# A change to a kernel

A Trainium2 kernel in raw Bass. Each change is traced through the code before it is run; then its result is given, and at the end why.

## The inputs

The reference program's inputs, by name, type and shape:

~~~text
x: float32 [50000, 128]
src: int32 [25000]
dst: int32 [25000]
L0_gnn_W1: float32 [128, 256]
L0_gnn_b1: float32 [256]
L0_gnn_W2: float32 [256, 128]
L0_gnn_b2: float32 [128]
L1_gnn_W_msg: float32 [128, 128]
L1_gnn_b_msg: float32 [128]
L1_gnn_W_att: float32 [256, 1]
L1_gnn_b_att: float32 [1]
L1_gnn_W_ih: float32 [384, 128]
L1_gnn_b_ih: float32 [384]
L1_gnn_W_hh: float32 [384, 128]
L1_gnn_b_hh: float32 [384]
L1_gnn_gamma: float32 [128]
L1_gnn_beta: float32 [128]
~~~

## The kernel

This version passes the check below. Parts that the changes do not touch are left out, as marked.

~~~python
from contextlib import ExitStack
import concourse.bass as bass
import numpy as np
from concourse import mybir
N = 50000
E = 25000
D = 128
P = 128
J = 4
GN = J * P
NG = -(-N // GN)
NP = NG * GN
NT = NG * J
TAIL = N - (NG - 1) * GN
U = 4
KEPT = 54
FREE = NG - KEPT
PAIRS = 4
OH_SLOTS = 2
ET = -(-E // P)
BATCHES = ET // (2 * PAIRS)
REST = ET // 2 - BATCHES * PAIRS
EP = ET * P
EL = EP + P
DM = D + 2
FAST_COLS = ((0, 172), (172, 170), (342, 170))
W = len(FAST_COLS)
WT = W * NG
WIDE = 2 * P
BACK = max(at - P * w for w, (at, n) in enumerate(FAST_COLS))
NOWHERE = 1000.0
PAD_DST = 65535
SKIP = 1 << 20
SURE = 1e30
LN_EPS = 1e-5
BN_EPS = 1e-5
ALU = mybir.AluOpType
ACT = mybir.ActivationFunctionType
AX_X = mybir.AxisListType.X
# ... lines 40 to 44 left out
    def __init__(self, cols, wide, shifts, parts, landings):
        self.cols = cols
        self.wide, self.shifts, self.parts = wide, shifts, parts
        self.landings = landings
    def gathered(self, n, g):
        per_group = 16 * self.landings
        return g.dma(4, self.landings) + per_group * n * groups_of_slot(g.slot(4), 4)
SLOW = Mode([(P * j, P) for j in range(J)], P, [0] * J, [[(j, 0)] for j in range(J)], 1)
FAST = Mode(FAST_COLS, WIDE, [at - P * w for w, (at, n) in enumerate(FAST_COLS)],
            [[(w, P * (j - w)) for w in (j - 1, j) if 0 <= w < W] for j in range(J)], W)
class Group:
    def __init__(self, i, c, kept=None, unroll=U):
        self.i, self.c, self.unroll = i, c, unroll
        self.index = i * unroll + c
        self.fixed = isinstance(i, int)
        self.kept = self.index >= FREE if self.fixed else kept
    def slot(self, k):
        return self.c % k
    def done(self):
        return self.i * self.unroll + (self.c + 1)
    def freed(self, k):
        return self.i * self.unroll + (self.c + 1 - k)
    def pairs(self):
        return self.i * (self.unroll // 2) + (self.c + 1) // 2
    def dma(self, k, n=1):
        return self.i * (16 * n * (self.unroll // k)) + 16 * n * (self.c // k + 1)
    def dma_freed(self, k, n=1):
        return self.i * (16 * n * (self.unroll // k)) + 16 * n * (self.c // k)
def groups_of_slot(u, k):
    return len(range(u, NG, k))
def wait_all_dmas(eng, slots, n=1, groups=NG):
    for u, sem in enumerate(slots):
        eng.wait_ge(sem, 16 * n * len(range(u, groups, len(slots))))
def wait(eng, sem, value):
    if isinstance(value, int) and value <= 0:
        return
    eng.wait_ge(sem, value)
def in_register(eng, value):
    return value if isinstance(value, int) else eng.to_reg(value)
def run_pass(eng, step, lag, kept_only=False, unroll=U):
    def at(i, u, kept=None):
        def group_of(stage_lag):
            g = Group(i, u - stage_lag, kept, unroll)
            return None if g.fixed and not (FREE if kept_only else 0) <= g.index < NG else g
        return group_of
    first, border, last = -(-(lag + unroll) // unroll), FREE // unroll, NG // unroll
    if not kept_only:
        for t in range(first * unroll):
            step(at(t // unroll, t % unroll))
        with eng.Fori(first, border) as i:
            for u in range(unroll):
                step(at(i, u, False))
    for t in range(border * unroll, (border + first) * unroll):
        step(at(t // unroll, t % unroll))
    with eng.Fori(border + first, last) as i:
        for u in range(unroll):
            step(at(i, u, True))
    for t in range(last * unroll, NG + lag):
        step(at(t // unroll, t % unroll))
def build_gnn(nc, x, src, dst, w1, b1, w2, b2, wmsg, bmsg, watt, batt, wih, bih, whh, bhh, gamma, beta, out):
    ctx = ExitStack()
    with ctx:
        def sb(name, shape, dt=F32):
            return ctx.enter_context(nc.sbuf_tensor(name, shape, dt))
        def sem(name):
            return ctx.enter_context(nc.semaphore(name))
        def sems(name, k):
            return [sem(f"{name}{u}") for u in range(k)]
        XP = nc.dram_tensor("XP", [NG, P, J * D], F32).ap()
        G2 = nc.dram_tensor("G2", [NG, P, J * D], F32).ap()
        MT = nc.dram_tensor("MT", [NG, P, J * DM], F32).ap()
        SUM = nc.dram_tensor("SUM", [NG, P, J * D], F32).ap()
        SUMM = nc.dram_tensor("SUMM", [NG, P, J * DM], F32).ap()
        OWN = nc.dram_tensor("OWN", [NG, P, J * D], F32).ap()
        YT = nc.dram_tensor("YT", [NG, P, GN], F32).ap()
        HT = nc.dram_tensor("HT", [FREE, P, GN], F32).ap()
        HN = nc.dram_tensor("HN", [FREE, P, GN], F32).ap()
        AD = nc.dram_tensor("AD", [NG, J, P], F32).ap()
# ... lines 123 to 127 left out
        def group_of_table(table, g):
            return table[bass.ds(g.index, 1)].rearrange("a p n -> (a p) n")
        bank = [ctx.enter_context(nc.psum_tensor(f"bank{b}", [P, 512], F32)) for b in range(8)]
# ... lines 131 to 133 left out
        after = sb("after", [P, P])
# ... lines 135 to 149 left out
        ROWI = sb("ROWI", [P, WT], I32)
        LOC = sb("LOC", [P, J * NG])
        WD = sb("WD", [P, J * NG])
        DINV = sb("DINV", [P, NT])
        DSQ = sb("DSQ", [P, NT])
        slow_i = sb("slow_i", [P, 1], I32)
        def several(name, n, shape, dt=F32):
            return [sb(f"{name}{u}", shape, dt) for u in range(n)]
# ... lines 158 to 174 left out
        def two(name, shape, dt=F32):
            return [sb(f"{name}{u}", shape, dt) for u in range(2)]
# ... lines 177 to 197 left out
        def kept(g, at=0, n=GN):
            return keep[:, bass.ds((g.index - FREE) * GN + at, n)]
# ... lines 200 to 205 left out
        win_one, win_q, win_run, win_deg = (tile[:, at:at + W * P].rearrange("p (w e) -> p w e", w=W)
                                            for tile in onehot for at in (0, W * P))
        first_steps = ExitStack()
        def early(name, shape, dt=F32):
            return first_steps.enter_context(nc.sbuf_tensor(name, shape, dt))
# ... lines 211 to 214 left out
        bound_c = early("bound_c", [P, W])
        inside_c = early("inside_c", [P, W])
# ... lines 217 to 227 left out
        held = early("held", [P, 1])
        unsorted = early("unsorted", [P, 1])
# ... lines 230 to 240 left out
        win_sf, win_df, win_ok, win_loc, win_wd = (after_hi[:, at * W * P:(at + 1) * W * P].rearrange("p (w e) -> p w e", w=W)
                                                   for at in range(5))
        win_eq = after_hi[:, 5 * W * P:5 * W * P + (W + 1) * P].rearrange("p (w e) -> p w e", w=W + 1)
        first_steps.close()
        pages = several("page", 28, [P, J * DM])[::-1]
        def names(*counts):
            left = iter(pages)
            return [[next(left)[:, 0:GN] for _ in range(n)] for n in counts]
        s_x, s_o = names(4, 4)
        a_x, a_xb, a_s, a_T, a_h0, a_h1, a_g, a_r = names(4, 4, 2, 2, 2, 2, 4, 4)
        n_r, n_z, n_T, n_h, n_a = names(4, 4, 4, 4, 2)
# ... lines 252 to 269 left out
        held_steps = sem("held_steps")
        run_steps = sem("run_steps")
# ... lines 272 to 274 left out
        dchain = sem("dchain")
# ... lines 276 to 283 left out
        n_in, n_yst, n_mst = sems("n_in", 4), sems("n_yst", 4), sems("n_mst", 8)
        n_oh, n_agg, n_zz, n_s6, n_sd, n_dq, n_var, n_root, n_rs, n_yy, n_tr, n_trc, n_mm, n_mc, n_adt, n_ad, n_hn, n_hk = (
            sem("n_" + k) for k in "oh agg zz s6 sd dq var root rs yy tr trc mm mc adt ad hn hk".split())
# ... lines 287 to 293 left out
        W_LOADS = 15
        CONSTS = 14
        ROUND = 16 * FREE // 4
        def general_clear(sp, n, table, width):
            flag = sp.value_load(slow_i[0:1, 0:1], min_val=0, max_val=1)
            with sp.If(flag > 0):
                with sp.Fori(0, NG) as g:
                    sp.dma_start(table[bass.ds(g, 1)].rearrange("a p n -> (a p) n"), zeros[:, 0:J * width])\
                      .then_inc(gen["clear"], 16)
# ... lines 303 to 324 left out
        def general_act(act, n):
            flag = act.value_load(slow_i[0:1, 0:1], min_val=0, max_val=1)
            with act.If(flag > 0):
                q = gen
                with act.Fori(0, ET) as t:
                    act.wait_ge(q["msg"], t + 1)
                    nc.scalar.activation(e_att[:, 1:2], e_att[:, 0:1], ACT.Sigmoid).then_inc(q["att"], 1)
        def general_tensor(pe, n, width):
            flag = pe.value_load(slow_i[0:1, 0:1], min_val=0, max_val=1)
            q = gen
            with pe.If(flag > 0):
                with pe.Fori(0, ET) as t:
                    pe.wait_ge(q["idx"], t + (n * ET + 1))
                    nc.tensor.transpose(bank[5][:, 0:P], e_col[:], ident[:]).then_inc(q["colT"], 1)
                    pe.wait_ge(q["same"], t + (n * ET + 1))
                    nc.tensor.matmul(bank[6][:, 0:width], e_same[:], e_msg[:, 0:width], start=True, stop=True).then_inc(q["prod"], 1)
        def general_vector(dve, n, width, link):
            flag = dve.value_load(slow_i[0:1, 0:1], min_val=0, max_val=1)
            q = gen
            with dve.If(flag > 0):
                with dve.Fori(0, ET) as t:
                    nc.vector.tensor_copy(one_src[:], e_src[:, bass.ds(t, 1)])
                    nc.vector.tensor_copy(one_tab[:], e_dst[:, bass.ds(t, 1)])
                    nc.vector.tensor_copy(one_f[:, 0:1], e_dstf[:, bass.ds(t, 1)])
                    nc.vector.tensor_scalar(e_col[:], ones[:], e_dstf[:, bass.ds(t, 1)], None, ALU.mult).then_inc(q["idx"], 1)
                    dve.wait_ge(q["colT"], t + (n * ET + 1))
                    dve.wait_ge(q["idx"], t + (n * ET + 1))
                    nc.vector.tensor_scalar(e_same[:], bank[5][:, 0:P], one_f[:, 0:1], None, ALU.is_equal).then_inc(q["place"], 1)
                    dve.wait_ge(q["place"], t * 3 + (3 * n * ET + 1))
                    nc.vector.tensor_tensor_reduce(e_junk[:], e_same[:], after[:], 1.0, 0.0, ALU.mult, ALU.add, one_f[:, 1:2])\
                      .then_inc(q["place"], 1)
                    dve.wait_ge(q["place"], t * 3 + (3 * n * ET + 2))
                    nc.vector.scalar_tensor_tensor(one_out[:], one_f[:, 1:2], float(SKIP), e_rowf[:, bass.ds(t, 1)], ALU.mult, ALU.add)\
                      .then_inc(q["place"], 1)
                    dve.wait_ge(q["rows"], t * 16 + (16 * n * ET + 16))
                    dve.wait_ge(q["rows2"], t * 16 + (16 * n * ET + 16))
                    if n == 2:
                        dve.wait_ge(q["attd"], t * 16 + 16)
                        nc.vector.tensor_tensor(e_att[:, 0:1], e_msg[:, D:D + 1], e_tgt[:, D + 1:DM], ALU.add).then_inc(q["msg"], 1)
                        dve.wait_ge(q["msg"], t + 1)
                        dve.wait_ge(q["att"], t + 1)
                        nc.vector.tensor_scalar(e_msg[:, 0:width], e_msg[:, 0:width], e_att[:, 1:2], None, ALU.mult).then_inc(q["same"], 1)
                    else:
                        dve.wait_ge(q["place"], t * 3 + (3 * n * ET + 3))
                        nc.vector.tensor_copy(one_f[:, 1:2], one_f[:, 0:1]).then_inc(q["same"], 1)
                    dve.wait_ge(q["prod"], t + (n * ET + 1))
                    nc.vector.tensor_tensor(e_new[:, 0:width], e_sum[:, 0:width], bank[6][:, 0:width], ALU.add).then_inc(q["total"], 1)
                    dve.wait_ge(q["total"], t + (n * ET + 1))
                    if n == 2:
                        nc.vector.memset(e_new[:, D:D + 1], SURE).then_inc(q["new"], 1)
                    else:
                        nc.vector.memset(one_f[:, 1:2], 0.0).then_inc(q["new"], 1)
                    dve.wait_ge(q["out"], t * 16 + (16 * n * ET + 16))
        @block.sync
        def _(sp):
# ... lines 380 to 392 left out
            with sp.Fori(0, KEPT) as i:
                sp.dma_start(keep[:, bass.ds(i * GN, GN)], x[bass.ds(i + FREE, 1)].rearrange("a p n -> (a p) n")).then_inc(kept_in, 16)
            def scale(group_of):
                if (g := group_of(0)) and not g.kept:
                    k = g.slot(4)
                    wait(sp, s_done, g.freed(4))
                    sp.dma_start(s_x[k], group_of_table(x, g)).then_inc(x_in[k], 16)
                if g := group_of(3):
                    k = g.slot(4)
                    done, half = in_register(sp, g.done()), in_register(sp, g.done() - FREE)
                    wait(sp, s_done, done)
                    if g.kept:
                        wait(sp, s_half, half)
                    sp.dma_start(group_of_table(XP, g), s_o[k]).then_inc(s_st[k], 16)
# ... lines 407 to 410 left out
            def conv(group_of):
                if (g := group_of(0)) and not g.kept:
                    k = g.slot(4)
                    wait(sp, a_xbs, g.freed(4))
                    wait(sp, a_scaled, g.freed(4))
                    sp.dma_start(a_x[k], group_of_table(x, g)).then_inc(x_in[k], 16)
                if g := group_of(6):
                    k = g.slot(4)
                    wait(sp, a_gs, g.done())
                    sp.dma_start(group_of_table(G2, g), a_g[k]).then_inc(a_st[k], 16)
                    wait(sp, a_rs, g.done())
                    sp.dma_start(group_of_table(OWN, g), a_r[k]).then_inc(a_st[k], 16)
# ... lines 423 to 425 left out
            def norm(group_of):
                if g := group_of(0):
                    k = g.slot(4)
                    wait(sp, n_zz, g.freed(4))
                    sp.dma_start(n_r[k], group_of_table(OWN, g)).then_inc(n_in[k], 16)
                if g := group_of(5):
                    k = g.slot(4)
                    wait(sp, n_trc, g.done())
                    sp.dma_start(group_of_table(YT, g), n_T[k]).then_inc(n_yst[k], 16)
                if g := group_of(7):
                    k = g.slot(8)
                    wait(sp, n_mc, g.done())
                    sp.dma_start(group_of_table(MT, g), n_m[k][:]).then_inc(n_mst[k], 16)
                    if not g.kept:
                        wait(sp, n_hk, g.done())
                        sp.dma_start(group_of_table(HN, g), n_h[g.slot(4)]).then_inc(h_st[g.slot(4)], 16)
                if g := group_of(8):
                    k = g.slot(8)
                    wait(sp, n_ad, g.done())
                    sp.dma_start(AD[bass.ds(g.index, 1)].rearrange("a j p -> (a j) p"), ad_row[k]).then_inc(n_mst[k], 16)
            run_pass(sp, norm, 8, unroll=8)
            wait_all_dmas(sp, n_yst)
            wait_all_dmas(sp, n_mst, 2)
            wait_all_dmas(sp, h_st, 1, FREE)
            general_clear(sp, 2, SUMM, DM)
            def gru(group_of):
# ... lines 452 to 468 left out
            run_pass(sp, gru, 7)
            wait_all_dmas(sp, h_st, 2, FREE)
            sp.wait_ge(c_sqs, NG)
            def final(group_of):
                if g := group_of(0):
                    k = g.slot(4)
                    wait(sp, o_tr, g.freed(4))
                    if not g.kept:
                        wait(sp, o_q, g.freed(4))
                        sp.dma_start(o_h[k], group_of_table(HT, g)).then_inc(h_in[k], 16)
                    sp.dma_start(o_y[k], group_of_table(YT, g)).then_inc(o_iny[k], 16)
                if g := group_of(9):
                    k = g.slot(4)
                    wait(sp, o_oo, g.done())
                    sp.dma_start(group_of_table(out, g), o_o[k]).then_inc(o_st[k], 16)
# ... lines 484 to 486 left out
        def _(pool):
            exact = dict(allow_small_or_imprecise_dtypes=True)
            nc.gpsimd.iota(bound_c[:, 0:1], [[0, 1]], base=FAST_COLS[0][0], channel_multiplier=GN, **exact).then_inc(consts, 1)
            nc.gpsimd.iota(bound_c[:, 1:2], [[0, 1]], base=FAST_COLS[1][0], channel_multiplier=GN, **exact).then_inc(consts, 1)
            nc.gpsimd.iota(bound_c[:, 2:3], [[0, 1]], base=FAST_COLS[2][0], channel_multiplier=GN, **exact).then_inc(consts, 1)
            nc.gpsimd.iota(bound_r[:, 0, :], [[GN, NG]], base=FAST_COLS[0][0], channel_multiplier=0, **exact).then_inc(consts, 1)
            nc.gpsimd.iota(bound_r[:, 1, :], [[GN, NG]], base=FAST_COLS[1][0], channel_multiplier=0, **exact).then_inc(consts, 1)
# ... lines 494 to 497 left out
            nc.gpsimd.iota(part_n[:], [[0, 1]], base=0, channel_multiplier=1, **exact).then_inc(consts, 1)
            nc.gpsimd.memset(win_one[:], 1.0).then_inc(consts, 1)
            for w, (at, n) in enumerate(FAST_COLS):
                last = nc.gpsimd.memset(inside_c[:, w:w + 1], float(n))
# ... lines 502 to 517 left out
            def gathers(n, rows, sums, width, used_rows):
# ... lines 519 to 532 left out
                with pool.If(flag > 0):
                    for index in range(NG):
# ... lines 535 to 537 left out
                        nc.gpsimd.dma_start(gath[k][:, :, 0:width],
                                            sums[index].rearrange("p (j d) -> p j d", d=width)).then_inc(landed[k], 16)
                    for u in range(4):
                        pool.wait_ge(landed[u], 16 * SLOW.landings * (n + 1) * groups_of_slot(u, 4))
# ... lines 542 to 549 left out
            wait_all_dmas(pool, n_yst)
            wait_all_dmas(pool, n_mst, 2)
            general_pool(pool, 2, mt_rows, summ_rows, DM)
            pool.wait_ge(n_agg, NG)
            gathers(2, mt_rows, SUMM, DM, c_agg)
        @block.scalar
        def _(act):
            act.wait_ge(w_loaded, 16 * W_LOADS)
            act.wait_ge(deg_plus, 1)
            nc.scalar.activation(root[:], deg[:], ACT.Sqrt).then_inc(rooted, 1)
            act.wait_ge(dinv_ready, 1)
            act.wait_ge(kept_in, 16 * KEPT)
            def scale(group_of):
                if g := group_of(0):
                    k = g.slot(4)
                    if g.fixed and g.index == FREE:
                        act.wait_ge(run_steps, 1)
                        nc.scalar.activation(win_q[0:NG], win_deg[0:NG], ACT.Sqrt).then_inc(run_steps, 1)
                    wait(act, s_done, g.freed(4))
                    if g.kept:
                        wait(act, s_half, g.freed(4) - FREE)
                    nc.scalar.activation(scl[k][:], DINV[:, bass.ds(g.index * J, J)], ACT.Copy).then_inc(s_dd, 1)
                    if not g.kept:
                        wait(act, x_in[k], g.dma(4))
                    wait(act, s_st[k], g.dma_freed(4))
                    wait(act, s_dd, g.done())
                    for j in range(3 if g.kept else 0, J):
                        own = slice(j * D, (j + 1) * D)
                        last = nc.scalar.activation(s_o[k][:, own], kept(g, j * D, D) if g.kept else s_x[k][:, own],
                                                    ACT.Copy, scale=scl[k][:, j:j + 1])
                    last.then_inc(s_done, 1)
            run_pass(act, scale, 0)
            wait_all_dmas(act, s_st)
            def conv(group_of):
# ... lines 584 to 595 left out
                if g := group_of(0):
                    k = g.slot(2)
                    if not g.kept:
                        wait(act, x_in[g.slot(4)], g.dma(4) + ROUND)
                    wait(act, a_agg, g.freed(2))
                    for j in range(J):
# ... lines 602 to 607 left out
            def norm(group_of):
                if g := group_of(2):
                    k = g.slot(4)
                    wait(act, n_var, g.done())
                    nc.scalar.activation(st_q[k][:], st_v[k][:], ACT.Sqrt, bias=eps_sb[:, 0:1], scale=1.0 / D).then_inc(n_root, 1)
                if g := group_of(3):
                    k = g.slot(4)
                    wait(act, n_rs, g.done())
                    wait(act, n_mst[g.slot(8)], g.dma_freed(8, 2))
                    for j in range(J):
                        last = nc.scalar.activation(n_m[g.slot(8)][:, j * DM:j * DM + D], n_z[k][:, j * D:(j + 1) * D], ACT.Identity,
                                                    bias=st_m[k][:, j:j + 1], scale=st_r[k][:, j:j + 1])
                    last.then_inc(n_yy, 1)
                if g := group_of(4):
                    k = g.slot(4)
                    wait(act, n_tr, g.done())
                    wait(act, n_yst[k], g.dma_freed(4))
                    wait(act, n_mm, g.freed(4))
                    nc.scalar.activation(n_T[k], bank[2 + g.slot(2)][:], ACT.Copy).then_inc(n_trc, 1)
                if g := group_of(6):
                    k = g.slot(4)
                    wait(act, n_hn, g.done())
                    if not g.kept:
                        wait(act, h_st[k], g.dma_freed(4))
                    nc.scalar.activation(kept(g) if g.kept else n_h[k], bank[6 + g.slot(2)][:], ACT.Copy).then_inc(n_hk, 1)
                if g := group_of(7):
                    k = g.slot(4)
                    wait(act, n_adt, g.done())
                    wait(act, n_mst[g.slot(8)], g.dma_freed(8, 2))
                    nc.scalar.activation(ad_row[g.slot(8)], bank[5][0:J, 0:P], ACT.Copy).then_inc(n_ad, 1)
            run_pass(act, norm, 7, unroll=8)
            wait_all_dmas(act, n_yst)
            wait_all_dmas(act, n_mst, 2)
            wait_all_dmas(act, h_st, 1, FREE)
            general_act(act, 2)
            def gru(group_of, mode):
# ... lines 644 to 662 left out
                if g := group_of(0):
                    k = g.slot(4)
                    wait(act, c_ina[k], g.dma(4))
                    wait(act, landed[k], mode.gathered(2, g))
                    wait(act, c_oh, g.freed(2))
# ... lines 668 to 671 left out
                if g := group_of(5):
# ... lines 673 to 676 left out
                    nc.scalar.activation(c_sq[:, 0:n], kept(g, 0, n) if g.kept else c_h[k], ACT.Square,
                                         accum_out=hsq[:, bass.ds(g.index, 1)]).then_inc(c_sqs, 1)
            act.wait_ge(bn_ok, 1)
            flag = act.value_load(slow_i[0:1, 0:1], min_val=0, max_val=1)
# ... lines 681 to 686 left out
            act.wait_ge(c_hh, NG)
            wait_all_dmas(act, h_st, 2, FREE)
            def final(group_of):
                if (g := group_of(3)) and g.c % 2:
# ... lines 691 to 704 left out
        def _(dve):
            count = [0]
            def link(ins):
                count[0] += 1
                ins.then_inc(dchain, 1)
                dve.wait_ge(dchain, count[0])
# ... lines 711 to 715 left out
            dve.wait_ge(consts, 6)
            nc.vector.tensor_scalar(ended[:], bound_r[:], last_f[:, 0:1], None, ALU.is_gt).then_inc(coarse, 1)
            nc.vector.tensor_scalar(hi_i[:], dst_e[:], 7, None, ALU.logical_shift_right)
            link(nc.vector.tensor_scalar(lo_i[:], dst_e[:], P - 1, None, ALU.bitwise_and))
# ... lines 720 to 722 left out
            def one_hots(n):
                slot, at, pairs = n % OH_SLOTS, n * PAIRS, PAIRS if n < BATCHES else REST
                wait(dve, oh_used, n + 1 - OH_SLOTS)
                def one_hot_pairs(made, parts, width):
                    return nc.vector.tensor_tensor(made[:, slot, 0:pairs], col_h[:, 0:width, :].unsqueeze(1).to_broadcast([P, pairs, width, 2]),
                                                   parts[:, at:at + pairs, :].unsqueeze(2).to_broadcast([P, pairs, width, 2]), ALU.is_equal)
                one_hot_pairs(oh_lo, lo_f, P)
                one_hot_pairs(oh_hi, hi_f, NT).then_inc(oh_ready, 1)
# ... lines 731 to 733 left out
            nc.vector.tensor_scalar(coarse_f[q], bank[1][q, 0:W], float(P - 1), None, ALU.min)
            nc.vector.tensor_scalar(coarse_i[q], bank[1][q, 0:W], float(P - 1), None, ALU.min).then_inc(coarse, 1)
            one_hots(1)
            one_hots(2)
# ... lines 738 to 745 left out
            dve.wait_ge(oh_used, BATCHES + 1)
            nc.vector.tensor_scalar(deg[:], bank[0][:, 0:NT], 1.0, None, ALU.add).then_inc(deg_plus, 1)
            dve.wait_ge(rooted, 1)
            dve.wait_ge(deg_plus, 1)
# ... lines 750 to 753 left out
            nc.vector.tensor_tensor(DINV[:], DINV[:], t_a[:], ALU.mult).then_inc(dinv_ready, 1)
            dve.wait_ge(dinv_ready, 1)
            nc.vector.tensor_tensor(DSQ[:], DINV[:], DINV[:], ALU.mult)
            dve.wait_ge(windows, 16 * 2 * W)
            def table_row(to, of, tmp):
                link(nc.vector.tensor_scalar(to, of, P - 1, 2, ALU.bitwise_and, ALU.logical_shift_left))
                link(nc.vector.tensor_scalar(tmp, of, 7, J - 1, ALU.logical_shift_right, ALU.bitwise_and))
                link(nc.vector.tensor_tensor(to, to, tmp, ALU.bitwise_or))
                link(nc.vector.tensor_scalar(tmp, of, 9, 9, ALU.logical_shift_right, ALU.logical_shift_left))
                link(nc.vector.tensor_tensor(to, to, tmp, ALU.bitwise_or))
            def per_window(col):
                return col[q].unsqueeze(2).to_broadcast([NG, W, P])
            def in_one_row(t, first, last):
                return t[q].rearrange("p w e -> p (w e)")[:, first:last]
            link(nc.vector.tensor_copy(win_df[q], win_dst[q]))
            link(nc.vector.tensor_tensor(win_loc[q], win_df[q], per_window(bound_c), ALU.subtract))
            link(nc.vector.tensor_tensor(win_ok[q], win_loc[q], per_window(inside_c), ALU.is_lt))
            link(nc.vector.scalar_tensor_tensor(win_ok[q], win_loc[q], 0.0, win_ok[q], ALU.is_ge, ALU.mult))
            link(nc.vector.tensor_tensor(win_q[q, :, 0:P - 1], win_df[q, :, 0:P - 1], win_df[q, :, 1:P], ALU.is_gt))
            link(nc.vector.memset(win_q[q, :, P - 1:P], 0.0))
            nc.vector.tensor_reduce(unsorted[q], in_one_row(win_q, 0, W * P), AX_X, ALU.add)
            link(nc.vector.tensor_reduce(held[q], in_one_row(win_ok, 0, W * P), AX_X, ALU.add))
            nc.vector.tensor_tensor(held[q], held[q], unsorted[q], ALU.subtract).then_inc(held_steps, 1)
            link(nc.vector.tensor_tensor(in_one_row(win_eq, 1, W * P), in_one_row(win_df, 1, W * P), in_one_row(win_df, 0, W * P - 1),
                                         ALU.is_equal))
            link(nc.vector.memset(win_eq[q, :, 0:1], 0.0))
            link(nc.vector.tensor_tensor_scan(in_one_row(win_run, 0, W * P), in_one_row(win_eq, 0, W * P), in_one_row(win_one, 0, W * P),
                                              0.0, ALU.mult, ALU.add))
            link(nc.vector.tensor_tensor_scan(in_one_row(win_deg, 0, W * P)[:, ::-1], in_one_row(win_eq, 1, W * P + 1)[:, ::-1],
                                              in_one_row(win_run, 0, W * P)[:, ::-1], 0.0, ALU.mult, ALU.max))
            nc.vector.tensor_scalar(win_deg[q], win_deg[q], 1.0, None, ALU.add).then_inc(run_steps, 1)
            link(nc.vector.scalar_tensor_tensor(win_loc[q], win_loc[q], NOWHERE, win_ok[q], ALU.add, ALU.mult))
            link(nc.vector.tensor_scalar(win_loc[q], win_loc[q], -NOWHERE, None, ALU.add))
            table_row(win_t[q], win_src[q], win_u[q])
            link(nc.vector.tensor_copy(win_sf[q], win_t[q]))
            link(nc.vector.scalar_tensor_tensor(win_sf[q], win_ok[q], -float(SKIP), win_sf[q], ALU.mult, ALU.add))
            nc.vector.tensor_scalar(win_sf[q], win_sf[q], float(SKIP), None, ALU.add).then_inc(windows_f, 1)
            dve.wait_ge(held_steps, 2)
            nc.vector.tensor_scalar(slow_i[:], bank[5][:, 0:1], float(E), None, ALU.not_equal)
            dve.wait_ge(w_loaded, 16 * W_LOADS)
            nc.vector.tensor_tensor(brz_sb[:], bih_sb[:, 0:2], bhh_sb[:, 0:2], ALU.add).then_inc(bn_ok, 1)
            dve.wait_ge(fold_steps, 1)
            nc.vector.scalar_tensor_tensor(whh_sb[:], bank[6][:, 0:3 * D], -1.0 / D, whh_sb[:], ALU.mult, ALU.add)
            nc.vector.scalar_tensor_tensor(watt_sb[:], bank[7][:, D:D + 2], -1.0 / D, watt_sb[:], ALU.mult, ALU.add)
            link(nc.vector.scalar_tensor_tensor(wa_sb[:], bank[7][:, 0:D], -1.0 / D, wm_sb[:], ALU.mult, ALU.add))
            nc.vector.scalar_tensor_tensor(wa_sb[:], bm_row[:], 1.0 / D, wa_sb[:], ALU.mult, ALU.add).then_inc(fold_steps, 1)
            dve.wait_ge(windows_T, 1)
            nc.vector.tensor_copy(ROWI[:], bank[3][:, 0:WT])
            nc.vector.tensor_copy(LOC[:, 0:WT], bank[4][:, 0:WT])
            dve.wait_ge(fold_steps, 3)
            nc.vector.tensor_copy(waT_sb[:], bank[1][:, 0:D]).then_inc(fold_steps, 1)
            dve.wait_ge(fold_steps, 5)
            nc.vector.tensor_copy(wc_sb[:], bank[6][:, 0:3 * D]).then_inc(fold_steps, 1)
            table_row(e_src[:], src_e[:], hi_i[:])
            table_row(e_dst[:], dst_e[:], hi_i[:])
            nc.vector.tensor_copy(e_rowf[:], e_dst[:])
            link(nc.vector.tensor_copy(e_dstf[:], dst_e[:]))
            for rows in (*gath, zeros, e_msg, e_sum, e_tgt):
                nc.vector.memset(rows[:], 0.0)
            nc.vector.memset(e_att[:], 0.0).then_inc(ready, 1)
            def edge_weights():
                dve.wait_ge(run_steps, 2)
                link(nc.vector.reciprocal(win_wd[q], win_q[q]))
                link(nc.vector.tensor_tensor(win_run[q], win_wd[q], win_wd[q], ALU.mult))
                link(nc.vector.tensor_tensor(win_run[q], win_run[q], win_deg[q], ALU.mult))
                link(nc.vector.tensor_scalar(win_run[q], win_run[q], -0.5, 1.5, ALU.mult, ALU.add))
                nc.vector.tensor_tensor(win_wd[q], win_wd[q], win_run[q], ALU.mult).then_inc(run_steps, 1)
                dve.wait_ge(run_steps, 4)
                link(nc.vector.tensor_copy(WD[:, 0:WT], bank[7][:, 0:WT]))
            def scale(group_of):
                if g := group_of(0):
                    k = g.slot(4)
                    if g.fixed and g.index == FREE + 2:
                        edge_weights()
                    wait(dve, s_dd, g.done())
                    wait(dve, s_st[k], g.dma_freed(4))
                    for j in range(3):
                        last = nc.vector.tensor_scalar(s_o[k][:, j * D:(j + 1) * D], kept(g, j * D, D),
                                                       scl[k][:, j:j + 1], None, ALU.mult)
                    last.then_inc(s_half, 1)
            dve.wait_ge(kept_in, 16 * KEPT)
            run_pass(dve, scale, 0, kept_only=True)
            flag = dve.value_load(slow_i[0:1, 0:1], min_val=0, max_val=1)
            with dve.If(flag > 0):
                nc.vector.tensor_copy(LOC[:], part_n[:, 0:1].to_broadcast([P, J * NG])).then_inc(gen["tables"], 1)
                nc.vector.tensor_copy(WD[:].rearrange("p (j g) -> p j g", j=J), DINV[:].rearrange("p (g j) -> p j g", j=J))\
                  .then_inc(gen["tables"], 1)
                dve.wait_ge(gen["tables"], 2)
            general_vector(dve, 0, D, link)
            wait_all_dmas(dve, s_st)
            row_b2 = b2_row[:].unsqueeze(1).to_broadcast([P, J, D])
            def by_tile(rows):
                return rows.rearrange("p (j d) -> p j d", j=J)
            def both_ways(step, lag, unroll=U):
                flag = dve.value_load(slow_i[0:1, 0:1], min_val=0, max_val=1)
                with dve.If(flag < 1):
                    run_pass(dve, lambda group_of: step(group_of, FAST), lag, unroll=unroll)
                with dve.If(flag > 0):
                    run_pass(dve, lambda group_of: step(group_of, SLOW), lag, unroll=unroll)
            def column(table, g, w):
                return table[:, bass.ds(g.index + w * NG, 1)]
            def conv(group_of, mode):
# ... lines 856 to 868 left out
                if g := group_of(1):
                    k = g.slot(4)
                    if not g.kept:
                        wait(dve, x_in[k], g.dma(4) + ROUND)
                    wait(dve, a_rs, g.freed(4))
                    nc.vector.tensor_tensor(by_tile(a_xb[k]), by_tile(kept(g) if g.kept else a_x[k]), row_b2, ALU.add).then_inc(a_xbs, 1)
                if g := group_of(4):
                    k = g.slot(4)
                    wait(dve, a_xbs, g.done())
                    wait(dve, a_gs, g.done())
                    for j in range(J):
                        own = slice(j * D, (j + 1) * D)
                        last = nc.vector.scalar_tensor_tensor(a_r[k][:, own], a_g[k][:, own], DINV[:, bass.ds(g.index * J + j, 1)],
                                                              a_xb[k][:, own], ALU.mult, ALU.add)
                    last.then_inc(a_rs, 1)
            both_ways(conv, 4)
            general_vector(dve, 1, D, link)
            wait_all_dmas(dve, a_st, 2)
            def norm(group_of, mode):
                if g := group_of(1):
                    k = g.slot(4)
                    wait(dve, n_in[k], g.dma(4))
                    wait(dve, n_agg, g.done())
                    wait(dve, n_yy, g.freed(4))
                    nc.vector.tensor_tensor(n_z[k], bank[g.slot(2)][:], n_r[k], ALU.add).then_inc(n_zz, 1)
                if g := group_of(0):
                    wait(dve, n_agg, g.freed(2))
                    for w, shift in enumerate(mode.shifts):
                        last = nc.vector.tensor_scalar(onehot[g.slot(2)][:, w * mode.wide:(w + 1) * mode.wide],
                                                       iota_b[:, BACK - shift:BACK - shift + mode.wide],
                                                       column(LOC, g, w), column(WD, g, w), ALU.is_equal, ALU.mult)
                    last.then_inc(n_oh, 1)
                if g := group_of(6):
                    k = g.slot(4)
                    wait(dve, n_mm, g.done())
                    nc.vector.tensor_tensor(by_tile(n_m[g.slot(8)][:])[:, :, D:DM], bank[4][:, 0:2 * J].rearrange("p (j a) -> p j a", j=J),
                                            batt_sb[:].unsqueeze(1).to_broadcast([P, J, 2]), ALU.add).then_inc(n_mc, 1)
                if g := group_of(1):
                    k = g.slot(4)
                    wait(dve, n_zz, g.done())
                    row_stats(g, lambda j: n_z[k][:, j * D:(j + 1) * D], n_s6, n_yy)
                normaliser(group_of(1), group_of(2), n_s6, n_sd, n_root, n_dq, n_var, n_rs)
            def row_stats(g, rows_of, s6, used):
                k = g.slot(4)
                wait(dve, used, g.freed(4))
                for j in range(J):
                    last = nc.vector.bn_stats(st6[k][:, j, :], rows_of(j))
                last.then_inc(s6, 1)
            def normaliser(g, e, s6, sd, rooted_, dq, var, rs):
# ... lines 918 to 922 left out
                if g:
                    k = g.slot(4)
                    wait(dve, s6, g.done())
                    part = [st6[k][:, :, n:n + 1].rearrange("p j a -> p (j a)") for n in range(6)]
                    nc.vector.tensor_tensor(st_d[k][:], part[1], part[4], ALU.subtract).then_inc(sd, 1)
                    nc.vector.tensor_tensor(st_s[k][:], part[1], part[4], ALU.add)
                    nc.vector.tensor_tensor(st_v[k][:], part[2], part[5], ALU.add)
# ... lines 930 to 942 left out
            wait_all_dmas(dve, n_mst, 2)
            wait_all_dmas(dve, h_st, 1, FREE)
            dve.wait_ge(n_hk, NG)
            def gru(group_of, mode):
# ... lines 947 to 954 left out
                if g := group_of(3):
                    k = g.slot(2)
                    wait(dve, c_rs, g.done())
                    if not g.kept:
                        wait(dve, h_in[g.slot(4)], g.dma(4))
                    nc.vector.scalar_tensor_tensor(c_t[k], kept(g) if g.kept else c_hn[g.slot(4)], bhh_sb[:, 2:3], c_r[k],
                                                   ALU.add, ALU.mult).then_inc(c_t1, 1)
# ... lines 962 to 964 left out
                if g := group_of(4):
                    k = g.slot(2)
                    wait(dve, c_ns, g.done())
                    nc.vector.scalar_tensor_tensor(c_r[k], c_y[g.slot(4)], -1.0, c_t[k], ALU.add, ALU.subtract).then_inc(c_ds, 1)
                    wait(dve, c_ds, g.done())
                    wait(dve, c_zs, g.done())
# ... lines 971 to 979 left out
                    nc.vector.scalar_tensor_tensor(h, c_r[k][:, 0:n], 1.0, c_t[k][:, 0:n], ALU.mult, ALU.add,
                                                   accum_out=hsum[:, bass.ds(g.index, 1)]).then_inc(c_hh, 1)
            both_ways(gru, 4)
            dve.wait_ge(c_sqs, NG)
# ... lines 984 to 988 left out
            link(nc.vector.scalar_tensor_tensor(bn[:, 4:5], bn[:, 1:2], 1.0 / N, bn[:, 4:5], ALU.mult, ALU.subtract))
            nc.vector.tensor_scalar(bn[:, 2:3], bn[:, 4:5], 0.0, None, ALU.max).then_inc(bn_v, 1)
            dve.wait_ge(bn_r, 1)
            link(nc.vector.reciprocal(bn[:, 4:5], bn[:, 3:4]))
            link(nc.vector.tensor_tensor(bn[:, 5:6], gb_sb[:, 0:1], bn[:, 4:5], ALU.mult))
            link(nc.vector.tensor_tensor(bn[:, 7:8], bn[:, 5:6], bn[:, 0:1], ALU.mult))
            link(nc.vector.tensor_tensor(bn[:, 6:7], gb_sb[:, 1:2], bn[:, 7:8], ALU.subtract))
            wait_all_dmas(dve, h_st, 2, FREE)
            def final(group_of):
                if g := group_of(0):
                    k = g.slot(4)
                    if not g.kept:
                        wait(dve, h_in[k], g.dma(4) + ROUND)
                    wait(dve, o_tr, g.freed(4))
                    nc.vector.tensor_scalar(o_t[k], kept(g) if g.kept else o_h[k], bn[:, 5:6], bn[:, 6:7],
# ... lines 1004 to 1016 left out
                if e:
                    k = e.slot(8) // 2
                    wait(dve, o_root, e.pairs())
                    nc.vector.reciprocal(p_r[k][:], p_q[k][:]).then_inc(o_dq, 1)
                if g:
                    k = g.slot(8) // 2
                    wait(dve, o_s6, g.done())
                    wait(dve, o_oo, g.freed(8))
                    part = [pst6[k][:, :, n:n + 1].rearrange("p j a -> p (j a)") for n in range(6)]
                    nc.vector.tensor_tensor(p_d[k][:], part[1], part[4], ALU.subtract).then_inc(o_sd, 1)
                    nc.vector.tensor_tensor(p_s[k][:], part[1], part[4], ALU.add)
                    nc.vector.tensor_tensor(p_v[k][:], part[2], part[5], ALU.add)
# ... lines 1029 to 1040 left out
        def _(pe):
# ... lines 1042 to 1058 left out
            nc.tensor.matmul(bank[7][:, D:D + 2], ones[:], watt_sb[:], start=True, stop=True).then_inc(fold_steps, 1)
            pe.wait_ge(held_steps, 1)
            nc.tensor.matmul(bank[5][:, 0:1], ones[0:NG, :], held[0:NG, :], start=True, stop=True).then_inc(held_steps, 1)
            pe.wait_ge(windows_f, 1)
            for win, b in ((win_sf, 3), (win_loc, 4)):
# ... lines 1064 to 1069 left out
            nc.tensor.matmul(bank[6][:, 0:3 * D], waT_sb[:], wih_sb[:], start=True, stop=True).then_inc(fold_steps, 1)
            pe.wait_ge(run_steps, 3)
            for w in range(W):
                last = nc.tensor.transpose(bank[7][:, w * NG:(w + 1) * NG], win_wd[0:NG, w, :], ident[0:NG, 0:NG])
            last.then_inc(run_steps, 1)
            pe.wait_ge(fold_steps, 6)
            pe.wait_ge(ready, 1)
            general_tensor(pe, 0, D)
            def both_ways(step, lag, unroll=U):
                flag = pe.value_load(slow_i[0:1, 0:1], min_val=0, max_val=1)
                with pe.If(flag < 1):
                    run_pass(pe, lambda group_of: step(group_of, FAST), lag, unroll=unroll)
                with pe.If(flag > 0):
                    run_pass(pe, lambda group_of: step(group_of, SLOW), lag, unroll=unroll)
# ... lines 1084 to 1116 left out
            def norm(group_of, mode):
                if g := group_of(0):
                    k = g.slot(2)
                    wait(pe, n_zz, g.freed(2))
                    wait(pe, n_oh, g.done())
                    wait(pe, landed[g.slot(4)], mode.gathered(1, g))
                    for j, parts in enumerate(mode.parts):
                        for i, (w, at) in enumerate(parts):
                            first = w * mode.wide + at
                            last = nc.tensor.matmul(bank[k][:, j * D:(j + 1) * D], onehot[k][:, first:first + P],
                                                    gath[g.slot(4)][:, w, 0:D], start=(i == 0), stop=(i == len(parts) - 1))
                    last.then_inc(n_agg, 1)
                if g := group_of(3):
                    k = g.slot(2)
                    wait(pe, n_yy, g.done())
                    wait(pe, n_trc, g.freed(2))
                    for j in range(J):
                        last = nc.tensor.transpose(bank[2 + k][:, j * P:(j + 1) * P], n_m[g.slot(8)][:, j * DM:j * DM + D], ident[:])
                    last.then_inc(n_tr, 1)
                if g := group_of(7):
                    wait(pe, n_mc, g.done())
                    wait(pe, n_ad, g.done() - 1)
                    nc.tensor.matmul(bank[5][0:J, 0:P], n_m[g.slot(8)][:].rearrange("p (j d) -> p j d", d=DM)[:, :, D + 1:DM]
                                     .rearrange("p j a -> p (j a)"), ident[:], start=True, stop=True).then_inc(n_adt, 1)
                if g := group_of(5):
                    y = n_T[g.slot(4)]
                    wait(pe, n_trc, g.done())
                    wait(pe, n_hk, g.freed(2))
                    nc.tensor.matmul(bank[6 + g.slot(2)][:], whh_sb[:, 2 * D:3 * D], y, start=True, stop=True).then_inc(n_hn, 1)
                    wait(pe, n_mc, g.done() - 1)
                    for j in range(J):
                        last = nc.tensor.matmul(bank[4][:, 2 * j:2 * j + 2], y[:, j * P:(j + 1) * P], watt_sb[:], start=True, stop=True)
                    last.then_inc(n_mm, 1)
# ... lines 1150 to 1195 left out
_INS = ["x", "src", "dst", "W1", "b1", "W2", "b2", "W_msg", "b_msg", "W_att", "b_att", "W_ih", "b_ih", "W_hh", "b_hh", "gamma", "beta"]
def kernel(**inputs):
# ... lines 1198 to 1205 left out
    def columns(v):
        return np.ascontiguousarray(v.reshape(-1, P).T)
# ... lines 1208 to 1215 left out
    args = [nc.dram_tensor(f"in_{k}", arrays[k].shape, mybir.dt.from_np(arrays[k].dtype), kind="ExternalInput").ap() for k in _INS]
    result = nc.dram_tensor("out_y", [NG, P, J * D], F32, kind="ExternalOutput").ap()
# ... lines 1218 to 1222 left out
~~~

## The check

Each version is built for the chip and then run in the instruction-level simulator with its race detector on. The run must end, and the outputs must be finite and agree with the reference within bounds. A version can fail by a data race, a semaphore race, a deadlock, NaN or inf, wrong values, a read of memory that it has not written, or a refusal by the build. The simulator fills memory that was never written with NaN and refuses most reads of bytes that still belong to an earlier tile. The race detector takes semaphore waits and drains, with what follows from them, as order. Queue order serves between TensorE's matmuls and transposes, except in the row-tile case below; on another engine it does not order a compute instruction's write after an earlier compute instruction's read, whatever the distance. It also counts as data races, when nothing orders them, two engines on one PSUM bank and 32-partition quadrant, reads included; two matmuls from different row tiles of one tiling mode into one bank and quadrant; and two Pool instructions in which different Q7 cores both read or both write the same 16 partitions, the cores being counted from each operand's start partition. A wait on an engine's compute instruction covers its earlier compute instructions. Most reads of SBUF or PSUM bytes last written under another tensor's name are refused, padding included.

## Change 1, to the kernel above

~~~diff
--- before.py
+++ after.py
@@ -562,7 +562,7 @@
             def scale(group_of):
                 if g := group_of(0):
                     k = g.slot(4)
-                    if g.fixed and g.index == FREE:
+                    if g.fixed and g.index == U - 1:
                         act.wait_ge(run_steps, 1)
                         nc.scalar.activation(win_q[0:NG], win_deg[0:NG], ACT.Sqrt).then_inc(run_steps, 1)
                     wait(act, s_done, g.freed(4))
@@ -766,6 +766,14 @@
             def in_one_row(t, first, last):
                 return t[q].rearrange("p w e -> p (w e)")[:, first:last]
             link(nc.vector.tensor_copy(win_df[q], win_dst[q]))
+            link(nc.vector.tensor_tensor(in_one_row(win_eq, 1, W * P), in_one_row(win_df, 1, W * P), in_one_row(win_df, 0, W * P - 1),
+                                         ALU.is_equal))
+            link(nc.vector.memset(win_eq[q, :, 0:1], 0.0))
+            link(nc.vector.tensor_tensor_scan(in_one_row(win_run, 0, W * P), in_one_row(win_eq, 0, W * P), in_one_row(win_one, 0, W * P),
+                                              0.0, ALU.mult, ALU.add))
+            link(nc.vector.tensor_tensor_scan(in_one_row(win_deg, 0, W * P)[:, ::-1], in_one_row(win_eq, 1, W * P + 1)[:, ::-1],
+                                              in_one_row(win_run, 0, W * P)[:, ::-1], 0.0, ALU.mult, ALU.max))
+            nc.vector.tensor_scalar(win_deg[q], win_deg[q], 1.0, None, ALU.add).then_inc(run_steps, 1)
             link(nc.vector.tensor_tensor(win_loc[q], win_df[q], per_window(bound_c), ALU.subtract))
             link(nc.vector.tensor_tensor(win_ok[q], win_loc[q], per_window(inside_c), ALU.is_lt))
             link(nc.vector.scalar_tensor_tensor(win_ok[q], win_loc[q], 0.0, win_ok[q], ALU.is_ge, ALU.mult))
@@ -774,14 +782,6 @@
             nc.vector.tensor_reduce(unsorted[q], in_one_row(win_q, 0, W * P), AX_X, ALU.add)
             link(nc.vector.tensor_reduce(held[q], in_one_row(win_ok, 0, W * P), AX_X, ALU.add))
             nc.vector.tensor_tensor(held[q], held[q], unsorted[q], ALU.subtract).then_inc(held_steps, 1)
-            link(nc.vector.tensor_tensor(in_one_row(win_eq, 1, W * P), in_one_row(win_df, 1, W * P), in_one_row(win_df, 0, W * P - 1),
-                                         ALU.is_equal))
-            link(nc.vector.memset(win_eq[q, :, 0:1], 0.0))
-            link(nc.vector.tensor_tensor_scan(in_one_row(win_run, 0, W * P), in_one_row(win_eq, 0, W * P), in_one_row(win_one, 0, W * P),
-                                              0.0, ALU.mult, ALU.add))
-            link(nc.vector.tensor_tensor_scan(in_one_row(win_deg, 0, W * P)[:, ::-1], in_one_row(win_eq, 1, W * P + 1)[:, ::-1],
-                                              in_one_row(win_run, 0, W * P)[:, ::-1], 0.0, ALU.mult, ALU.max))
-            nc.vector.tensor_scalar(win_deg[q], win_deg[q], 1.0, None, ALU.add).then_inc(run_steps, 1)
             link(nc.vector.scalar_tensor_tensor(win_loc[q], win_loc[q], NOWHERE, win_ok[q], ALU.add, ALU.mult))
             link(nc.vector.tensor_scalar(win_loc[q], win_loc[q], -NOWHERE, None, ALU.add))
             table_row(win_t[q], win_src[q], win_u[q])
@@ -811,26 +811,23 @@
             for rows in (*gath, zeros, e_msg, e_sum, e_tgt):
                 nc.vector.memset(rows[:], 0.0)
             nc.vector.memset(e_att[:], 0.0).then_inc(ready, 1)
-            def edge_weights():
-                dve.wait_ge(run_steps, 2)
-                link(nc.vector.reciprocal(win_wd[q], win_q[q]))
-                link(nc.vector.tensor_tensor(win_run[q], win_wd[q], win_wd[q], ALU.mult))
-                link(nc.vector.tensor_tensor(win_run[q], win_run[q], win_deg[q], ALU.mult))
-                link(nc.vector.tensor_scalar(win_run[q], win_run[q], -0.5, 1.5, ALU.mult, ALU.add))
-                nc.vector.tensor_tensor(win_wd[q], win_wd[q], win_run[q], ALU.mult).then_inc(run_steps, 1)
-                dve.wait_ge(run_steps, 4)
-                link(nc.vector.tensor_copy(WD[:, 0:WT], bank[7][:, 0:WT]))
             def scale(group_of):
                 if g := group_of(0):
                     k = g.slot(4)
-                    if g.fixed and g.index == FREE + 2:
-                        edge_weights()
                     wait(dve, s_dd, g.done())
                     wait(dve, s_st[k], g.dma_freed(4))
                     for j in range(3):
                         last = nc.vector.tensor_scalar(s_o[k][:, j * D:(j + 1) * D], kept(g, j * D, D),
                                                        scl[k][:, j:j + 1], None, ALU.mult)
                     last.then_inc(s_half, 1)
+            dve.wait_ge(run_steps, 2)
+            link(nc.vector.reciprocal(win_wd[q], win_q[q]))
+            link(nc.vector.tensor_tensor(win_run[q], win_wd[q], win_wd[q], ALU.mult))
+            link(nc.vector.tensor_tensor(win_run[q], win_run[q], win_deg[q], ALU.mult))
+            link(nc.vector.tensor_scalar(win_run[q], win_run[q], -0.5, 1.5, ALU.mult, ALU.add))
+            nc.vector.tensor_tensor(win_wd[q], win_wd[q], win_run[q], ALU.mult).then_inc(run_steps, 1)
+            dve.wait_ge(run_steps, 4)
+            link(nc.vector.tensor_copy(WD[:, 0:WT], bank[7][:, 0:WT]))
             dve.wait_ge(kept_in, 16 * KEPT)
             run_pass(dve, scale, 0, kept_only=True)
             flag = dve.value_load(slow_i[0:1, 0:1], min_val=0, max_val=1)
@@ -885,12 +882,6 @@
             general_vector(dve, 1, D, link)
             wait_all_dmas(dve, a_st, 2)
             def norm(group_of, mode):
-                if g := group_of(1):
-                    k = g.slot(4)
-                    wait(dve, n_in[k], g.dma(4))
-                    wait(dve, n_agg, g.done())
-                    wait(dve, n_yy, g.freed(4))
-                    nc.vector.tensor_tensor(n_z[k], bank[g.slot(2)][:], n_r[k], ALU.add).then_inc(n_zz, 1)
                 if g := group_of(0):
                     wait(dve, n_agg, g.freed(2))
                     for w, shift in enumerate(mode.shifts):
@@ -898,6 +889,12 @@
                                                        iota_b[:, BACK - shift:BACK - shift + mode.wide],
                                                        column(LOC, g, w), column(WD, g, w), ALU.is_equal, ALU.mult)
                     last.then_inc(n_oh, 1)
+                if g := group_of(1):
+                    k = g.slot(4)
+                    wait(dve, n_in[k], g.dma(4))
+                    wait(dve, n_agg, g.done())
+                    wait(dve, n_yy, g.freed(4))
+                    nc.vector.tensor_tensor(n_z[k], bank[g.slot(2)][:], n_r[k], ALU.add).then_inc(n_zz, 1)
                 if g := group_of(6):
                     k = g.slot(4)
                     wait(dve, n_mm, g.done())
~~~

### Trace

1. The diff, hunk by hunk.
- Hunk 1: ScalarE's `activation(win_q[0:NG], win_deg[0:NG], ACT.Sqrt)` moves from group `FREE` (44) to group `U - 1` (3). It touches `win_q`, `win_deg` and `run_steps`.
- Hunks 2 and 3: the VectorE block `win_eq`, `win_run`, `win_deg` with `.then_inc(run_steps, 1)` moves ahead of the `win_loc`/`win_ok`/`win_q`/`unsorted`/`held` block. It touches `dchain`, `run_steps` and `held_steps`.
- Hunk 4: the body of `edge_weights` leaves VectorE's `scale` pass (group `FREE + 2`) and runs before `wait_ge(kept_in, ...)`. It touches `win_wd`, `win_q`, `win_run`, `win_deg`, `bank[7]`, `WD` and `run_steps` 2 to 4.
- Hunks 5 and 6: in VectorE's `norm`, the `n_z` add (lag 1, `n_zz`, `bank[0..1]`) moves behind the one-hot build (lag 0, `n_oh`, `onehot`).

2. Numbers. NG = ceil(50000/512) = 98, FREE = 98 − 54 = 44, W = 3. For `run_pass(act, scale, 0)`, first = ceil(4/4) = 1, so t = 0..3 are unrolled with an integer `i`. At t = 3, `Group(0, 3)` is fixed with index 3 = `U - 1`. The Sqrt is still emitted exactly once, after groups 0, 1 and 2.

3. Are the `run_steps` counts still in one order?
- Value 1 comes from VectorE's `tensor_scalar(win_deg[q], win_deg[q], 1.0, None, ALU.add)`.
- Value 2 comes from ScalarE's Sqrt, behind `act.wait_ge(run_steps, 1)`.
- Value 3 comes from the last VectorE `win_wd` multiply, behind `dve.wait_ge(run_steps, 2)`.
- Value 4 comes from TensorE's transposes into `bank[7]`, behind `pe.wait_ge(run_steps, 3)`.

Each increment sits behind a wait for the value before it, so each wait has one increment that meets it. The semaphore itself is sound.

4. What does value 1 now cover? By the check's rule, a wait on an engine's compute instruction covers its earlier compute instructions. In the old order the increment stood after these three lines:
- `link(tensor_tensor(win_q[q, :, 0:P - 1], win_df[...], win_df[...], ALU.is_gt))`
- `link(memset(win_q[q, :, P - 1:P], 0.0))`
- `tensor_reduce(unsorted[q], in_one_row(win_q, 0, W * P), AX_X, ALU.add)`

`win_q` served first as scratch for the sortedness test and then as the Sqrt's output. `act.wait_ge(run_steps, 1)` ordered the second use after the first. In the new order the increment comes before all three lines. Value 1 covers the `win_df` copy, `win_eq`, the two scans and the `win_deg` add, and no access to `win_q`.

5. Do the bytes overlap? `win_q` is the view `tile[:, W*P:2*W*P]` of the first `onehot` tile, columns 384 to 767. `per_window` broadcasts `col[q]` to `[NG, W, P]`, so `q` spans NG partitions, the same count as the `win_q[0:NG]` that the Sqrt writes. The Sqrt writes all 3 × 128 columns. VectorE writes columns 0..126 of each window, then column 127, then reads all 384. The two engines touch the same tensor and the same bytes.

6. Does another ScalarE wait order the Sqrt against those three VectorE instructions? The printed waits ahead of the Sqrt are these:
- `w_loaded` and `kept_in` are DMA semaphores. The `kept_in` loop on the sync queue shows no wait, and lines 380 to 392 before it are left out.
- `deg_plus` and `dinv_ready` are incremented by VectorE before `dve.wait_ge(windows, 16 * 2 * W)`, so before any window work.
- For groups 0..2, `s_done` waits `g.freed(4)` = −3, −2, −1 and is skipped; for group 3 it is 0 and comes after the Sqrt anyway.
- `x_in[k]` waits 16, for sync-queue loads whose printed wait is `s_done` alone.
- `s_st[k]` waits `dma_freed(4)` = 0 and is skipped.
- `s_dd` is ScalarE's own semaphore.

`held_steps`, `windows_f`, `bn_ok` and `dchain` are incremented after the `win_q` accesses, and ScalarE's printed stream waits on none of them before group 3. In the other direction, VectorE first waits for the Sqrt at `dve.wait_ge(run_steps, 2)`, far behind the `is_gt` line. Its `link` waits are on its own `dchain`. The Trainium skill ("Trainium Architecture — The Big Picture") states that the engines run in parallel and synchronize only through semaphores. The Sqrt's write of `win_q` is therefore unordered against VectorE's two writes and its `tensor_reduce` read of the same bytes. This is a data race in SBUF.

7. What would follow in values? If the Sqrt lands before the `is_gt`, `reciprocal(win_wd[q], win_q[q])` reads zeros and ones, which gives inf. If it lands between the memset and the reduce, `unsorted` is non-zero and `slow_i` flips to the slow path. Both lie downstream of the unordered pair.

8. The moved scan block's own inputs. `win_df` is written by the linked copy directly before it. `win_one` comes from the GpSimd memset counted on `consts`; VectorE's printed wait is `consts, 6`, and any later one is in left-out lines, so this order cannot be settled from the printed lines. The unlinked `win_deg` add is now followed by `tensor_tensor(win_loc, win_df, bound_c)`, which touches neither `win_deg` nor `win_run`. VectorE's next read of `win_deg` is behind `run_steps` 2, which follows from value 1. The unlinked `held` subtract is now followed by a `win_loc` update, whose earlier reader, the `win_ok` instruction, was linked.

9. Can hunk 4 deadlock? VectorE now waits for `run_steps` 2 before its kept pass. ScalarE reaches group 3 with the waits of step 6, and `s_half` is waited only for kept groups, from index 44. TensorE reaches `pe.wait_ge(run_steps, 3)` after `fold_steps` 5, and VectorE gives `windows_f` and its `fold_steps` increments before the new position. `ready` is incremented just ahead of the moved block. No cycle forms among the printed lines. TensorE's writes to `bank[7]` follow value 3, which covers VectorE's earlier reads of `bank[7][:, 0:D]` and `bank[7][:, D:D + 2]`. The `WD` copy follows value 4.

10. Hunks 5 and 6, at step t. The one-hot build for group t waits `n_agg` ≥ t − 1, that is TensorE's groups up to t − 2. Then the `n_z` add for group t − 1 waits `n_agg` ≥ t.
- t = 0: the wait is −1 and is skipped, and no lag-1 group exists.
- t = 2: the build into `onehot[0]` needs `n_agg` ≥ 1, which covers TensorE's read for group 0. TensorE's group 1 needs `n_oh` ≥ 2 (step 1) and `n_zz` ≥ 0.
- t = 50: TensorE's group 49 needs `n_zz` ≥ 48, given by group 47 at step 48, and `n_oh` ≥ 50, given at step 49.
- t = 98: only the lag-1 stage runs, for group 97, with `n_agg` ≥ 98.

Every wait is met by an earlier step, and `wait(dve, n_agg, g.freed(2))` protects the `onehot` slot. `row_stats` still waits `n_zz` at `g.done()`.

11. Weighing. No tensor, operand or shape is new, so the build has nothing new to refuse. The `run_steps` chain, the hoisted weight block and the `norm` swap close on printed waits. The fault of steps 4 to 6 does not close: the increment that releases ScalarE's write of `win_q` now precedes VectorE's scratch use of `win_q`, with no printed wait either way. That lack of order holds on every schedule and arises in the set-up phase, ahead of any inf from step 7. The forecast is a data race on `win_q`.

Verdict before the run: it fails with a data race (chance of passing: 4 in 100).

### Result

The version failed with a data race.

~~~text
RaceCondition: Single-core race (core 0)
WRITE(onehot0) without proper synchronization with prior op WRITE(onehot0) which is Activation instruction #17, but this WRITE is only synchronized with Activation instructions through #1.
Prior Instruction I-4332 : ACT Activation wait:S[run_steps]>=1 out=[dt.float32@onehot0_set+384:[[768, 98], [1, 384]]] in=[dt.float32@onehot1_set+384:[[768, 98], [1, 384]], 0, 1, 0] func=ActivationFunctionType.Sqrt  update:S[run_steps]++1
Current Instruction I-8472 : DVE TensorTensor wait:S[dchain]>=20 out=[dt.float32@onehot0_set+384:[[768, 98], [128, 3], [1, 127]]] in=[dt.float32@oh_hi_set+384:[[3136, 98], [128, 3], [1, 127]], dt.float32@oh_hi_set+385:[[3136, 98], [128, 3], [1, 127]]] op=AluOpType.is_gt  update:S[dchain]++1
~~~

## Trying a fix

Steps 4 to 6 found this: I-4332 is ScalarE's Sqrt writing `win_q` (`onehot0_set+384`) behind `run_steps` 1; I-8472 is VectorE's `is_gt`, with `dchain` 20. Value 1 must cover the `unsorted` reduce, so that instruction takes over the increment.

~~~diff
--- before.py
+++ after.py
@@ -774,5 +774,5 @@
             link(nc.vector.tensor_tensor_scan(in_one_row(win_deg, 0, W * P)[:, ::-1], in_one_row(win_eq, 1, W * P + 1)[:, ::-1],
                                               in_one_row(win_run, 0, W * P)[:, ::-1], 0.0, ALU.mult, ALU.max))
-            nc.vector.tensor_scalar(win_deg[q], win_deg[q], 1.0, None, ALU.add).then_inc(run_steps, 1)
+            nc.vector.tensor_scalar(win_deg[q], win_deg[q], 1.0, None, ALU.add)
             link(nc.vector.tensor_tensor(win_loc[q], win_df[q], per_window(bound_c), ALU.subtract))
             link(nc.vector.tensor_tensor(win_ok[q], win_loc[q], per_window(inside_c), ALU.is_lt))
@@ -780,5 +780,5 @@
             link(nc.vector.tensor_tensor(win_q[q, :, 0:P - 1], win_df[q, :, 0:P - 1], win_df[q, :, 1:P], ALU.is_gt))
             link(nc.vector.memset(win_q[q, :, P - 1:P], 0.0))
-            nc.vector.tensor_reduce(unsorted[q], in_one_row(win_q, 0, W * P), AX_X, ALU.add)
+            nc.vector.tensor_reduce(unsorted[q], in_one_row(win_q, 0, W * P), AX_X, ALU.add).then_inc(run_steps, 1)
             link(nc.vector.tensor_reduce(held[q], in_one_row(win_ok, 0, W * P), AX_X, ALU.add))
             nc.vector.tensor_tensor(held[q], held[q], unsorted[q], ALU.subtract).then_inc(held_steps, 1)
~~~

Value 1 now covers both `win_q` scratch writes, the reduce's read and the earlier `win_deg` add. `run_steps` keeps four increments, and VectorE reaches the reduce without waiting for the Sqrt, so no cycle arises. The scans and the Sqrt stay early. The remaining risk is a fault hidden by this one, in the hoisted weight block or the `norm` swap; left-out lines such as those of `conv` bear on it, but the printed waits make one unlikely. Chance of passing: 90 in 100.

The patched version passed the check.

The pass confirms that the unordered pair is gone, and no second fault showed; the patched version was not run on a chip. The patch cures the fault: value 1 now follows VectorE's last scratch use of `win_q`. It gives up the overlap of the Sqrt with the sortedness test and with the `win_loc` and `win_ok` instructions ahead of it. Moving the three test lines ahead of the scans would serve too, since they read only `win_df` and their own output. The hoisted weight block and the `norm` swap were not tested alone.

## Why change 1 failed

The deciding rule is the check's: a wait on an engine's compute instruction covers its earlier compute instructions, and none that follow it. In the passing kernel the `win_deg` add, which carried the increment, stood behind the sortedness test, so `act.wait_ge(run_steps, 1)` protected `win_q`.

A chip would be exposed too, since only semaphores order the two engines. With the Sqrt first, the test overwrites the roots (not run).

The trace in hindsight. Step 4 decided it, and steps 5 and 6 hold on the shared bytes and the missing wait. Step 6 rested partly on left-out sync lines; the message shows that they gave no order. Its list is wrong on one point: `dchain` is also incremented before the `win_q` accesses, though ScalarE's printed stream does not wait on it. Step 10 is false in "t = 98: only the lag-1 stage runs": `group_of(6)` (group 92) and the normaliser's `group_of(2)` (group 96) run as well, and only the lag-0 build is absent. Step 8's doubt over `win_one` is settled for the checker, as the patched version keeps the scans in the new place. It also keeps the hoisted weight block and the `norm` swap of steps 9 and 10. Step 7's inf was not run.

To carry over. When a semaphore increment is moved earlier in an engine's stream, list the instructions it no longer covers and compare their buffers with what the waiting engine reads or writes after its wait, unless another wait orders the two; look especially at a view that serves first as scratch and then as another engine's output.
